# A change to a kernel

A Trainium2 kernel in raw Bass. Each change is traced through the code before it is run; then its result is given, and at the end why.

## The inputs

The reference program's inputs, by name, type and shape:

~~~text
x: float32 [2, 256, 128]
ctx_1024: float32 [2, 512, 128]
g_xattn: float32 [1]
g_ffn: float32 [1]
L0_xattn_Wq1: float32 [128, 512]
L0_xattn_Wk1: float32 [128, 512]
L0_xattn_Wv1: float32 [128, 512]
L0_xattn_Wk2: float32 [128, 512]
L0_xattn_Wv2: float32 [128, 512]
L0_xattn_Wo: float32 [512, 128]
L0_xattn_bo: float32 [128]
L0_ffn_gate_w: float32 [128, 8]
L0_ffn_gate_b: float32 [8]
L0_ffn_w1: float32 [8, 128, 512]
L0_ffn_b1: float32 [8, 512]
L0_ffn_w2: float32 [8, 512, 128]
L0_ffn_b2: float32 [8, 128]
L0_ffn_ws1: float32 [128, 512]
L0_ffn_bs1: float32 [512]
L0_ffn_ws2: float32 [512, 128]
L0_ffn_bs2: float32 [128]
~~~

## The kernel

This version passes the check below. Parts that the changes do not touch are left out, as marked.

~~~python
from contextlib import ExitStack
from math import log
import concourse.bass as bass
from concourse import mybir
F32 = mybir.dt.float32
F16 = mybir.dt.float16
ALU = mybir.AluOpType
ACT = mybir.ActivationFunctionType
AX_X = mybir.AxisListType.X
P = 128
B = 2
T1 = 256
T2 = 512
D = 128
HEADS = 8
DH = 64
INNER = HEADS * DH
PAIRS = HEADS // 2
KEYS = T1 + T2
KT = KEYS // P
QT = T1 // P
NT = B * QT
NH = B * HEADS
E = 8
NE = E + 1
HID = 512
HC = HID // P
NW = 6
WK2, WK1, WQ, WV2, WV1, WO = range(NW)
RING = 7
EORDER = [E] + list(range(E))
EPS = 1e-5
S_ACTV = 64.0
S_W = 1024.0
# ... lines 35 to 39 left out
PICKED = 3.0e38
KT2 = 2
UPP = KT // KT2
NPAIR = B * PAIRS
NU = NPAIR * UPP
RINGP = 7
RINGE = 3
CHUNK0 = -(UPP + 1)
DOUBLE0 = 15
FFN0 = NU
NF = B * NE
# ... lines 51 to 60 stand in the diff
    p, c = divmod(s - CHUNK0, UPP)
    return (p, c) if 0 <= p < NPAIR else None
def shift_of(s):
    p, r = divmod(s + 1, UPP)
    return p if r == 0 and 0 <= p < NPAIR else None
def values_of(s):
    if s >= NU + 1:
        return NH - 2 + s - (NU + 1) if s <= NU + 2 else None
    p, r = divmod(s - (UPP + 2), UPP)
# ... lines 70 to 77 stand in the diff
    3: [(("v", 0, 5), 7)],
    4: [(("k", 0, 3), 4), (("q", 3), 7)],
# ... lines 80 to 87 left out
}
PLACED = PRE + [it for s in sorted(LATE) for it in LATE[s]]
# ... lines 90 to 96 stand in the diff
def items_at(s):
    if s >= 0:
        return late_items(s - 1)
    return [n for r in range(CHUNK0, 0) for n in late_items(r)] if s == -1 else []
def banks_of(n):
    return {BANK[n], BANK[n] + 1} if ITEMS[n][0] == "k" else {BANK[n]}
def before(n, banks):
    return max([m + 1 for m in range(n) if banks_of(m) & set(banks)], default=0)
# ... lines 105 to 111 stand in the diff
def score_buf(u):
    return 0 if u < DOUBLE0 else (u - DOUBLE0 + 1) % 2
def score_before(u):
    return max([v + 1 for v in range(u) if score_buf(v) == score_buf(u)], default=0)
LO_LAST = NU - 1
HB = 3
# ... lines 118 to 127 stand in the diff
        if s == BIAS_STEP:
            uses.append(("b1", 0))
        for b, t in tail_of(s):
# ... lines 131 to 136 stand in the diff
    with stack:
        def sb(name, shape, dt):
            return stack.enter_context(nc.sbuf_tensor(name, shape, dt))
        def sem(name):
            return stack.enter_context(nc.semaphore(name))
# ... lines 142 to 147 left out
        wf = sb("wf", [P, 2, NE, 2, 512], F16)
# ... lines 149 to 151 left out
        hid = prob[:, 0:2, :]
        hid_hi = kflat[:, 0:HB * HC * T1].rearrange("p (u n) -> p u n", u=HB)
        hid_lo = kflat[:, HB * HC * T1:2 * HB * HC * T1].rearrange("p (u n) -> p u n", u=HB)
# ... lines 155 to 163 left out
        part = sb("part", [P, 2, 2, 2, QT], F32)
# ... lines 165 to 171 left out
        acc = sb("acc", [P, NT, D], F32)
# ... lines 173 to 178 left out
        b2_rows = sb("b2_rows", [NE, D], F32)
# ... lines 180 to 197 left out
        first = sb("first", [P, NT, E], F32)
# ... lines 199 to 201 left out
        gsum = sb("gsum", [P, NT], F32)
        gtop = sb("gtop", [P, NT, 2], F32)
        comb = sb("comb", [P, NT, NE], F32)
        comb_s = sb("comb_s", [P, NT, NE], F32)
        combT = cT[0:NE, 0, :].bitcast(F32)
# ... lines 207 to 212 stand in the diff
        o_ps = banks[:, 6, 0:QT * (DH + 1)].rearrange("p (q d) -> p q d", q=QT)
# ... lines 214 to 220 stand in the diff
        ld_w = [sem(f"ld_w{w}") for w in range(NW)]
        ld_f = [sem(f"ld_f{j}") for j in range(NE)]
# ... lines 223 to 232 left out
        item_ps = sem("item_ps")
        item_hi, item_lo = sem("item_hi"), sem("item_lo")
        max_ps = sem("max_ps")
        part_done = sem("part_done")
# ... lines 237 to 248 left out
        misc_done = sem("misc_done")
        pick_done, gate_done, gate_sum = sem("pick_done"), sem("gate_done"), sem("gate_sum")
# ... lines 251 to 256 stand in the diff
        hh_done, hl_done = sem("hh_done"), sem("hl_done")
        hd_done = sem("hd_done")
        y_ps = sem("y_ps")
        y_done = sem("y_done")
        stored = sem("stored")
        x_d = x.rearrange("b (t p) d -> p (b t) d", p=P)
        ctx_d = ctx_in.rearrange("b (t p) d -> b p t d", p=P)
        out_d = out.rearrange("b (t p) d -> b p t d", p=P)
# ... lines 265 to 268 left out
        def ring_f(j):
            return ring[:, (3 + j) % RING]
# ... lines 271 to 282 left out
        def _(sp):
            def load_a(w):
# ... lines 285 to 288 left out
                else:
                    sp.dma_start(dst, w_d[w]).then_inc(ld_w[w], 16)
            def load_f(j):
                e = EORDER[j]
                slot = ring_f(j)
                src1, src2 = (ws1, ws2) if e == E else (w1[e], w2[e])
# ... lines 295 to 302 stand in the diff
            sp.dma_start(x_sb[:, :, :], x_d).then_inc(ld_x, 16)
            sp.dma_start(ctx_sb[0], ctx_d[0]).then_inc(ld_ctx[0], 16)
            for w in (WK2, WK1, WQ):
                load_a(w)
            sp.dma_start(gates[:, 0:1], g_xattn.partition_broadcast(P)).then_inc(ld_small, 16)
            sp.dma_start(gates[:, 1:2], g_ffn.partition_broadcast(P)).then_inc(ld_small, 16)
            sp.dma_start(bo_sb[:, :], bo.partition_broadcast(P)).then_inc(ld_bo, 16)
# ... lines 310 to 313 left out
            sp.dma_start(ctx_sb[1], ctx_d[1]).then_inc(ld_ctx[1], 16)
            sp.dma_start(gb[:, :], gate_b.partition_broadcast(P)).then_inc(ld_rows, 16)
            sp.dma_start(gw[:, :], gate_w).then_inc(ld_rows, 16)
            sp.dma_start(b1_rows[0:E * HC, :], b1.rearrange("e (c p) -> (e c) p", p=P)).then_inc(ld_rows, 16)
            sp.dma_start(b1_rows[E * HC:, :], bs1.rearrange("(c p) -> c p", p=P)).then_inc(ld_rows, 16)
            sp.dma_start(b2_rows[0:E, :], b2).then_inc(ld_rows, 16)
# ... lines 320 to 329 stand in the diff
            def link(ins):
                nonlocal n
                n += 1
                ins.then_inc(pool_chain, 1)
                pool.wait_ge(pool_chain, n)
# ... lines 335 to 355 left out
            def early_hi(j):
                pool.wait_ge(ld_f[j], 32)
                nc.gpsimd.tensor_tensor(wf[:, 0, EORDER[j], :, :].rearrange("p a n -> p (a n)"),
                                        ring_f(j).rearrange("p a n -> p (a n)"),
                                        c_sw[:, :].broadcast_to([P, 2 * 512]), ALU.mult).then_inc(e_hi, 1)
            def early_scaled(j):
                src = ring_f(j).rearrange("p a n -> p (a n)")
                pool.wait_ge(e_hi, j + 1)
                nc.gpsimd.tensor_tensor(src, src, c_sw[:, :].broadcast_to([P, 2 * 512]), ALU.mult).then_inc(e_scaled, 1)
            def early_lo(j):
                pool.wait_ge(e_scaled, j + 1)
                nc.gpsimd.tensor_tensor(wf[:, 1, EORDER[j], :, :].rearrange("p a n -> p (a n)"),
                                        ring_f(j).rearrange("p a n -> p (a n)"),
                                        wf[:, 0, EORDER[j], :, :].rearrange("p a n -> p (a n)"),
                                        ALU.subtract).then_inc(e_lo, 1)
            def lo_by_pool(w):
                n = BY_POOL.index(w)
                pool.wait_ge(wp_hi, n + 1)
                pool.wait_ge(wp_scaled, n + 1)
                nc.gpsimd.tensor_tensor(wa[:, 1, w, :], ring_a(w), wa[:, 0, w, :], ALU.subtract).then_inc(wp_lo, 1)
            def add_bias():
                pool.wait_ge(tanh_done, 1)
                pool.wait_ge(ld_bo, 16)
                link(nc.gpsimd.tensor_scalar(bo_sb[:, :], bo_sb[:, :], gates[:, 2:3], None, ALU.mult))
# ... lines 380 to 390 stand in the diff
                nc.gpsimd.tensor_tensor(p_lo[:, u % RINGP, :, :].rearrange("p a n -> p (a n)"), prob[:, u % RINGE, :],
                                        p_hi[:, u % RINGP, :, :].rearrange("p a n -> p (a n)"),
                                        ALU.subtract).then_inc(pl_done, 1)
# ... lines 394 to 413 stand in the diff
                        at = slice(QT * b, QT * b + QT)
                        pool.wait_ge(var_ready, 2 + b)
                        link(nc.gpsimd.tensor_scalar(vare[:, t:t + QT], mv[:, t:t + QT, 1], EPS, None, ALU.add))
                        link(nc.gpsimd.tensor_tensor(rstd[:, t:t + QT], vare[:, t:t + QT], c_mhalf[:, t:t + QT],
                                                     ALU.pow))
                        link(nc.gpsimd.tensor_scalar(away[:, 0, at], mv[:, t:t + QT, 0], -1.0, None, ALU.mult))
                        nc.gpsimd.tensor_tensor(away[:, 1, at], away[:, 0, at], rstd[:, t:t + QT],
                                                ALU.mult).then_inc(rstd_ready, 1)
                    if s == TAIL_GATE:
                        at = slice(QT * b, QT * b + QT)
                        pool.wait_ge(pick_done, b + 1)
                        link(nc.gpsimd.tensor_tensor(gdiff[:, at], top8[:, at, 1], top8[:, at, 0], ALU.subtract))
                        link(nc.gpsimd.tensor_tensor(gexp[:, at], c_e[:, :], gdiff[:, at], ALU.pow))
                        for t in range(QT * b, QT * b + QT):
                            link(nc.gpsimd.tensor_scalar(first[:, t, :], logit[:, t, 0:E], top8[:, t, 0:1],
                                                         gexp[:, t:t + 1], ALU.is_equal, ALU.max))
# ... lines 430 to 442 stand in the diff
                act.wait_ge(ld_w[w], 16)
                nc.scalar.activation(wa[:, 0, w, :], ring_a(w), ACT.Copy, scale=S_W).then_inc(w_hi, 1)
            def tanh_gates():
                act.wait_ge(ld_small, 32)
                nc.scalar.activation(gates[:, 2:4], gates[:, 0:2], ACT.Tanh).then_inc(tanh_done, 1)
                act.wait_ge(tanh_done, 1)
                nc.scalar.activation(scales[:, 0:1], gates[:, 2:3], ACT.Copy,
                                     scale=1.0 / (S_ACTV * S_W)).then_inc(scales_done, 1)
                nc.scalar.activation(scales[:, 1:2], gates[:, 3:4], ACT.Copy, scale=1.0 / S_W).then_inc(scales_done, 1)
            def scaled_for_pool(w):
                act.wait_ge(ld_w[w], 16)
                nc.scalar.activation(wa[:, 0, w, :], ring_a(w), ACT.Copy, scale=S_W).then_inc(wp_hi, 1)
                act.wait_ge(wp_hi, BY_POOL.index(w) + 1)
                nc.scalar.activation(ring_a(w), ring_a(w), ACT.Copy, scale=S_W).then_inc(wp_scaled, 1)
            def item_of(n):
                item = ITEMS[n]
                for w in SPLIT_BY_ACT.get(n, []):
                    split_a(w)
                act.wait_ge(item_ps, n + 1)
                src = item_out(n)
                kind = item[0]
                if kind == "tx":
                    dst, s = xT[:, 0, :], S_ACTV
                elif kind == "tc":
                    dst, s = cT[:, 0, item[1] * T2:(item[1] + 1) * T2], S_ACTV
                elif kind == "k":
                    _, b, p = item
                    dst, s = k_nat[:, 0, b, p, :], 1.0 / S_W
                elif kind == "q":
                    dst, s = q_nat[:, 0, :, item[1], :], 1.0 / S_W
                    src = src.rearrange("p (b n) -> p b n", b=B)
                else:
                    _, b, t = item
                    dst, s = v_hi[:, b * KT + t, :, 0:DH], 1.0 / S_W
                    src = src.rearrange("p (h d) -> p h d", d=DH)
# ... lines 478 to 486 stand in the diff
                    act.wait_ge(pl_done, u - RINGE + 1)
                nc.scalar.activation(prob[:, u % RINGE, :], units(u).rearrange("p a n -> p (a n)"), ACT.Exp,
                                     scale=DH ** -0.5 / S_SCORE).then_inc(exp_done, 1)
            def make_hi(u):
                act.wait_ge(exp_done, u + 1)
                if u >= RINGP:
                    act.wait_ge(pv_ps, 2 * QT * ((u - RINGP) // UPP + 1))
                nc.scalar.activation(p_hi[:, u % RINGP, :, :].rearrange("p a n -> p (a n)"), prob[:, u % RINGE, :],
                                     ACT.Copy).then_inc(ph_act, 1)
# ... lines 496 to 500 left out
            def combine(b):
                act.wait_ge(gate_sum, b + 1)
                tiles = slice(QT * b, QT * b + QT)
                for t in range(QT * b, QT * b + QT):
                    nc.scalar.activation(comb[:, t, 0:E], first[:, t, :], ACT.Identity,
                                         scale=gtop[:, t, 0:1]).then_inc(comb_part, 1)
                act.wait_ge(comb_part, QT * (b + 1))
                nc.scalar.activation(comb_s[:, tiles, :], comb[:, tiles, :], ACT.Identity,
                                     scale=scales[:, 1:2]).then_inc(comb_ready, 1)
            for i in range(CHUNK0, STEPS):
# ... lines 511 to 517 stand in the diff
                        act.wait_ge(misc_ps, MISC[(s, b)] + 1)
                        t = QT * b + s
                        nc.scalar.activation(oT[:, 0, t, :], tail_bank(b, s), ACT.Copy,
                                             scale=S_ACTV).then_inc(misc_hi, 1)
                    if s == TAIL_X:
                        act.wait_ge(misc_ps, MISC[(s, b)] + 1)
                        nc.scalar.activation(x2h[:, 0, b * T1:(b + 1) * T1], misc[:, 0:T1], ACT.Copy,
                                             scale=S_ACTV).then_inc(misc_hi, 1)
# ... lines 526 to 536 stand in the diff
                if 0 <= k < NF:
                    e = EORDER[k % NE]
                    if k < 2:
                        act.wait_ge(pl_done, NU - 2 + k)
                    else:
                        act.wait_ge(hl_done, k - 1)
                        if shared(k - 1) > 0:
                            act.wait_ge(hd_done, shared(k - 1))
                    for c in range(HC):
                        act.wait_ge(h_ps, HC // 2 * k + c // 2 + 1)
                        nc.scalar.activation(hid[:, k % 2, c * T1:(c + 1) * T1],
# ... lines 548 to 553 stand in the diff
                    nc.scalar.activation(wf[:, 0, EORDER[j], :, :], ring_f(j), ACT.Copy, scale=S_W).then_inc(f_hi, 1)
        @block.vector
        def _(dve):
# ... lines 557 to 564 left out
            def link(ins):
                mark(ins)
                settle()
# ... lines 568 to 588 left out
            def split_a(w):
                dve.wait_ge(w_hi, SPLIT_AT[w])
                nc.vector.scalar_tensor_tensor(out=wa[:, 1, w, :], in0=ring_a(w), scalar=S_W, in1=wa[:, 0, w, :],
                                               op0=ALU.mult, op1=ALU.subtract).then_inc(w_lo, 1)
            def item_of(n):
                item = ITEMS[n]
                if item[0] == "tx":
                    normalise_rows(x_sb, 0, NT, 1)
                for w in SPLIT_BEFORE.get(n, []):
                    split_a(w)
                dve.wait_ge(item_hi, n + 1)
                src = item_out(n)
                kind = item[0]
                if kind == "tx":
                    dst, hi, s = xT[:, 1, :], xT[:, 0, :], S_ACTV
                elif kind == "tc":
                    cols = slice(item[1] * T2, (item[1] + 1) * T2)
                    dst, hi, s = cT[:, 1, cols], cT[:, 0, cols], S_ACTV
                elif kind == "k":
                    _, b, p = item
                    dst, hi, s = k_nat[:, 1, b, p, :], k_nat[:, 0, b, p, :], 1.0 / S_W
                elif kind == "q":
                    dst, hi, s = q_nat[:, 1, :, item[1], :], q_nat[:, 0, :, item[1], :], 1.0 / S_W
                    src = src.rearrange("p (b n) -> p b n", b=B)
                else:
                    t = item[1] * KT + item[2]
                    dst, hi, s = v_lo[:, t, :, :], v_hi[:, t, :, 0:DH], 1.0 / S_W
                    src = src.rearrange("p (h d) -> p h d", d=DH)
                nc.vector.scalar_tensor_tensor(out=dst, in0=src, scalar=s, in1=hi, op0=ALU.mult,
                                               op1=ALU.subtract).then_inc(item_lo, 1)
# ... lines 619 to 630 stand in the diff
            def whole_max(p):
                if p == 0:
                    dve.wait_ge(consts, 4)
                dve.wait_ge(part_done, UPP * (p + 1))
# ... lines 635 to 648 left out
            def normalise(j):
                b, h = divmod(j, HEADS)
                settle()
                nc.vector.tensor_tensor(o_sb[:, QT * b:QT * b + QT, h * DH:(h + 1) * DH], o_ps[:, :, 0:DH],
                                        rsum[:, j, :].unsqueeze(2).broadcast_to([P, QT, DH]),
                                        ALU.mult).then_inc(o_done, 1)
# ... lines 655 to 666 stand in the diff
                cols = slice(b * T1, (b + 1) * T1)
                dve.wait_ge(misc_ps, MISC[(s, b)] + 1)
                if s in (TAIL_O0, TAIL_O1, TAIL_X):
# ... lines 670 to 686 left out
                elif s == TAIL_GATE:
                    nc.vector.tensor_tensor(logit[:, tiles, 0:E], misc[:, 0:QT * E].rearrange("p (t e) -> p t e", e=E),
                                            gb[:, :].unsqueeze(1).broadcast_to([P, QT, E]),
                                            ALU.add).then_inc(misc_done, 1)
                    dve.wait_ge(misc_done, MISC[(s, b)] + 1)
# ... lines 692 to 695 left out
                    for t in range(QT * b, QT * b + QT):
                        last = nc.vector.match_replace(marked[:, t, :], pick8[:, t, :], logit[:, t, :], PICKED)
                        if t < QT * b + QT - 1:
# ... lines 699 to 708 stand in the diff
            def last_lo(u):
                dve.wait_ge(ph_act, u + 1)
# ... lines 711 to 729 stand in the diff
                    for n in items_at(i):
# ... lines 731 to 738 stand in the diff
                    reciprocals(values_of(i))
                    normalise(values_of(i))
                if chunk_of(i) is not None:
                    p, c = chunk_of(i)
# ... lines 743 to 748 stand in the diff
                k = i - FFN0 - 3
                if 0 <= k < NF:
                    b, e = k // NE, EORDER[k % NE]
                    dve.wait_ge(y_ps, k + 1)
                    if k % NE == 0:
                        dve.wait_ge(comb_ready, b + 1)
                    for t in range(QT):
                        if k >= 1:
                            dve.wait_ge(y_done, QT * (k - 1) + t + 1)
                        nc.vector.scalar_tensor_tensor(
# ... lines 759 to 773 stand in the diff
        @block.tensor
        def _(pe):
            def three(dst, w, a, start=True, stop=True):
# ... lines 777 to 785 left out
            def keep_warm(n, bank):
                for _ in range(n):
                    nc.tensor.matmul(banks[:, bank, 0:256], zeros[:, 0:P], zeros[:, :],
                                     start=True, stop=True)
# ... lines 790 to 792 left out
            def read_out(n):
                if n > 0:
                    pe.wait_ge(item_lo, n)
            def item_of(n):
                item = ITEMS[n]
                kind = item[0]
                dst = item_out(n)
                read_out(before(n, banks_of(n)))
                if kind == "tx":
                    keep_warm(WARM_LAYERNORM, 6)
                    for t in range(NT):
                        pe.wait_ge(xn_ready, t + 1)
                        last = nc.tensor.transpose(dst[:, t * P:(t + 1) * P], xn[:, t, :], ident[:, :])
                elif kind == "tc":
                    b = item[1]
                    pe.wait_ge(ld_ctx[b], 16)
                    for t in range(T2 // P):
                        last = nc.tensor.transpose(dst[:, t * P:(t + 1) * P], ctx_sb[b][:, t, :],
                                                   ident[:, :])
                elif kind == "k":
                    _, b, p = item
                    pair = slice(p * P, (p + 1) * P)
                    wait_split(pe, WK2)
                    pe.wait_ge(item_lo, ITEMS.index(("tc", b)) + 1)
                    three(dst[:, 0:T2], w_pair(WK2, pair), c_pair(slice(b * T2, (b + 1) * T2)))
                    wait_split(pe, WK1)
                    pe.wait_ge(item_lo, ITEMS.index(("tx", 0)) + 1)
                    last = three(dst[:, T2:KEYS], w_pair(WK1, pair), x_pair(slice(b * T1, (b + 1) * T1)))
                elif kind == "q":
                    p = item[1]
                    wait_split(pe, WQ)
                    last = three(dst, w_pair(WQ, slice(p * P, (p + 1) * P)), x_pair(slice(0, B * T1)))
                else:
                    _, b, t = item
                    if t < T2 // P:
                        wait_split(pe, WV2)
                        pe.wait_ge(item_lo, ITEMS.index(("tc", b)) + 1)
                        last = three(dst, c_pair(ctx_cols(b, t)), w_pair(WV2, slice(0, INNER)))
                    else:
                        wait_split(pe, WV1)
                        at = b * T1 + (t - T2 // P) * P
                        last = three(dst, x_pair(slice(at, at + P)), w_pair(WV1, slice(0, INNER)))
# ... lines 835 to 841 stand in the diff
            def k_of(p, half, hl, cols):
                b, pp = divmod(p, PAIRS)
                return k_nat[DH * half:DH * half + DH, hl, b, pp, cols]
            def max_chunk(p, c):
# ... lines 846 to 858 stand in the diff
                        for half in range(2):
                            last = nc.tensor.matmul(banks[:, half, q * T1:(q + 1) * T1],
                                                    q_of(p, half, 0, slice(q * P, q * P + P)),
                                                    k_of(p, half, 0, slice(T2, KEYS)), start=True, stop=True)
                last.then_inc(max_ps, 1)
# ... lines 864 to 868 left out
            def scores(u):
                p, third = divmod(u, UPP)
                b, pp = divmod(p, PAIRS)
                if score_before(u) > 0:
# ... lines 873 to 880 stand in the diff
                         for n in range(KT2) for half in range(2)]
# ... lines 882 to 890 stand in the diff
                if u == 0:
                    pe.wait_ge(consts, 5)
                if third == 0:
                    pe.wait_ge(shift_done, p + 1)
                for n, half, cols, keys in tiles:
                    rows = slice(DH * half, DH * half + DH)
# ... lines 897 to 907 stand in the diff
                if j == 0:
                    read_out(before(NI, [6]))
                else:
                    pe.wait_ge(o_done, j)
                if h == 0:
                    pe.wait_ge(item_lo, items_ready(*[("v", b, t) for t in range(KT)]))
                for q in range(QT):
                    for t in range(KT):
# ... lines 916 to 921 left out
                        cols = slice(t % KT2 * T1 + q * P, t % KT2 * T1 + q * P + P)
# ... lines 923 to 926 left out
                        last = nc.tensor.matmul(o_ps[:, q, :], pl, vh, start=False, stop=(t == KT - 1),
# ... lines 928 to 935 stand in the diff
                        last = nc.tensor.transpose(tail_bank(b, s)[:, c * P:(c + 1) * P],
                                                   o_sb[:, QT * b + s, c * P:(c + 1) * P], ident[:, :])
                elif s == TAIL_WO:
                    wait_split(pe, WO)
                    for q in range(QT):
                        t = QT * b + q
                        for c in range(INNER // P):
                            cols = slice(c * P, (c + 1) * P)
                            last = three(misc[:, q * D:(q + 1) * D], (oT[:, 0, t, cols], oT[:, 1, t, cols]),
                                         w_pair(WO, cols), start=(c == 0), stop=(c == INNER // P - 1))
                elif s == TAIL_X:
                    pe.wait_ge(xn_ready, NT + QT * (b + 1))
                    for q in range(QT):
                        last = nc.tensor.transpose(misc[:, q * P:(q + 1) * P], xn[:, QT * b + q, :], ident[:, :])
                elif s == TAIL_GATE:
                    pe.wait_ge(ld_rows, 96)
                    for q in range(QT):
                        at = b * T1 + q * P
                        last = nc.tensor.matmul(misc[:, q * E:(q + 1) * E], x2T[:, at:at + P], gw[:, :],
                                                start=True, stop=True)
# ... lines 956 to 967 stand in the diff
                if 0 <= i < NU:
                    scores(i)
                k = i - FFN0
                if 0 <= k < NF:
                    b, e = k // NE, EORDER[k % NE]
                    if k == 0:
                        pe.wait_ge(part_done, UPP * NPAIR)
                    if k == 1:
# ... lines 976 to 983 stand in the diff
                        pe.wait_ge(misc_done, MISC[(TAIL_X, b)] + 1)
                    tok = slice(b * T1, (b + 1) * T1)
                    for c in range(HC):
                        cols = slice(c * P, (c + 1) * P)
                        last = three(span(2 * (k % 2), HC * T1)[:, c * T1:(c + 1) * T1],
                                     (wf[:, 0, e, 0, cols], wf[:, 1, e, 0, cols]),
                                     (x2h[:, 0, tok], x2h[:, 1, tok]))
                        if c % 2 == 1:
                            last.then_inc(h_ps, 1)
# ... lines 993 to 996 left out
                if chunk_of(i) is not None:
                    max_chunk(*chunk_of(i))
# ... lines 999 to 1005 stand in the diff
                    pe.wait_ge(hl_done, k + 1)
                    if k >= 2:
                        pe.wait_ge(y_done, QT * (k - 1))
                    for q in range(QT):
                        for c in range(HC):
                            if q == 0 and c == HC // 2 and k in SHARED_LO:
                                pe.wait_ge(hd_done, shared(k) + 1)
                            at = c * T1 + q * P
                            cols = slice(c * P, (c + 1) * P)
                            last = three(banks[:, 4 + k % 2, q * D:(q + 1) * D],
                                         (hid_hi[:, k % HB, at:at + P], hid_lo[:, k % HB, at:at + P]),
                                         (wf[:, 0, e, 1, cols], wf[:, 1, e, 1, cols]),
                                         start=(c == 0), stop=(c == HC - 1))
# ... lines 1019 to 1025 stand in the diff
                    tail(b, s)
_INS = ['x', 'ctx_1024', 'g_xattn', 'g_ffn', 'L0_xattn_Wq1', 'L0_xattn_Wk1', 'L0_xattn_Wv1', 'L0_xattn_Wk2',
# ... lines 1028 to 1048 left out
~~~

## The check

Each version is built for the chip and then run in the instruction-level simulator with its race detector on. The run must end, and the outputs must be finite and agree with the reference within bounds. A version can fail by a data race, a semaphore race, a deadlock, NaN or inf, wrong values, a read of memory that it has not written, or a refusal by the build. The simulator fills memory that was never written with NaN and refuses most reads of bytes that still belong to an earlier tile.

## Change 1, to the kernel above

~~~diff
--- before.py
+++ after.py
@@ -51,10 +51,14 @@
 STEPS = FFN0 + NF + 4
 BIAS_STEP = 13
 EARLY = 3
+EARLY_HI_STEP = (4, 6)
+EARLY_LO_STEP = (6, 9)
 FSPLIT0 = FFN0 - EARLY
 TAIL_O0, TAIL_O1, TAIL_WO, TAIL_X, TAIL_GATE, TAIL_COMB, TAIL_B2 = TAIL_STAGES = range(7)
-TAIL_STEP = [dict(zip(TAIL_STAGES, (16, 17, 19, 22, 23, 25, 26))),
-             dict(zip(TAIL_STAGES, (27, 27, 28, 30, 31, 33, 34)))]
+TAIL_STEP = [dict(zip(TAIL_STAGES, (16, 17, 19, 22, 23, 28, 29))),
+             dict(zip(TAIL_STAGES, (27, 27, 28, 31, 32, 36, 37)))]
+COMB_STEP = [26, 35]
+IN_BANK6 = [(TAIL_O1, 1), (TAIL_COMB, 0), (TAIL_B2, 0)]
 def tail_of(s):
     return [(b, t) for b in range(B) for t in TAIL_STAGES if TAIL_STEP[b][t] == s]
 def chunk_of(s):
@@ -70,8 +74,8 @@
     return 2 * p + r if p >= 0 and r < 2 and p < NPAIR - 1 else None
 PRE = [(("tc", 0), 0), (("tx", 0), 2), (("k", 0, 0), 4), (("q", 0), 6)]
 LATE = {
-    -4: [(("k", 0, 1), 4)],
-    -3: [(("q", 1), 7)],
+    -3: [(("k", 0, 1), 4)],
+    -2: [(("q", 1), 7)],
     0: [(("k", 0, 2), 4), (("q", 2), 7)],
     1: [(("v", 0, 0), 4), (("v", 0, 1), 5), (("v", 0, 2), 7)],
     2: [(("v", 0, 3), 4), (("v", 0, 4), 5)],
@@ -90,7 +94,7 @@
 ITEMS = [it for it, _ in PLACED]
 BANK = [bank for _, bank in PLACED]
 NI = len(ITEMS)
-WARM_START, WARM_LAYERNORM, WARM_MAX, WARM_STEP = 14, 9, 4, (2, 4, 8, 0)
+WARM_START, WARM_LAYERNORM, WARM_MAX, WARM_STEP = 14, 9, 4, (0, 2, 12, 0)
 def late_items(s):
     n = len(PRE) + sum(len(LATE[r]) for r in LATE if r < s)
     return list(range(n, n + len(LATE.get(s, []))))
@@ -105,7 +109,7 @@
 def items_ready(*items):
     return max(ITEMS.index(it) for it in items) + 1
 SPLIT_BEFORE = {1: [WK2, WK1], 2: [WQ]}
-SPLIT_BY_ACT = {1: [WK2, WK1]}
+SPLIT_BY_ACT = {1: [WK2, WK1, WQ]}
 SPLIT_ORDER = [WK2, WK1, WQ, WV2, WV1, WO]
 BY_POOL = [WV2, WV1, WO]
 SPLIT_AT = {w: sum(1 for v in SPLIT_ORDER[:SPLIT_ORDER.index(w) + 1] if v not in BY_POOL) for w in SPLIT_ORDER}
@@ -118,10 +122,11 @@
 SHARED_LO = range(NF - 1, NF)
 def shared(k):
     return sum(1 for m in SHARED_LO if m < k)
-def hi_count(k):
-    return k + shared(k)
-def hid_parts(k):
-    return [(0, HC // 2), (HC // 2, HC)] if k in SHARED_LO else [(0, HC)]
+HI_BY_ACT = 7
+def hi_of_dve(k):
+    return (0, HC // 2) if k >= HI_BY_ACT else (0, HC)
+def lo_of_pool(k):
+    return (0, HC // 2) if k in SHARED_LO else (0, HC)
 def plan_misc():
     uses = []
     for s in range(STEPS):
@@ -131,6 +136,8 @@
             uses.append((t, b))
     return {u: n for n, u in enumerate(uses)}
 MISC = plan_misc()
+def same_bank_before(use):
+    return max([n + 1 for u, n in MISC.items() if n < MISC[use] and (u in IN_BANK6) == (use in IN_BANK6)], default=0)
 def block_kernel(nc, x, ctx_in, g_xattn, g_ffn, Wq1, Wk1, Wv1, Wk2, Wv2, Wo, bo,
                  gate_w, gate_b, w1, b1, w2, b2, ws1, bs1, ws2, bs2, out):
     stack = ExitStack()
@@ -207,6 +214,8 @@
         banks = stack.enter_context(nc.psum_tensor("banks", [P, 8, 512], F32))
         def span(first, n):
             return banks[:, first:first + 2, :].rearrange("p a n -> p (a n)")[:, 0:n]
+        def max_bank(p, c):
+            return 2 if (p, c) == (0, 1) else 0
         def units(u):
             first = 2 + 2 * score_buf(u)
             return banks[:, first:first + 2, :]
@@ -214,7 +223,7 @@
         shift_ps_rows = banks[:, 6, 512 - P:]
         misc = banks[:, 7, :]
         def tail_bank(b, s):
-            return banks[:, 6, :] if (b, s) == (1, TAIL_O1) else misc
+            return banks[:, 6, :] if (s, b) in IN_BANK6 else misc
         ld_x, ld_small, ld_bo, ld_rows = sem("ld_x"), sem("ld_small"), sem("ld_bo"), sem("ld_rows")
         ld_ctx = [sem(f"ld_ctx{b}") for b in range(B)]
         wp_hi, wp_scaled, wp_lo = sem("wp_hi"), sem("wp_scaled"), sem("wp_lo")
@@ -251,6 +260,8 @@
         comb_part, comb_ready = sem("comb_part"), sem("comb_ready")
         scales_done = sem("scales_done")
         e_scaled, e_hi, e_lo = sem("e_scaled"), sem("e_hi"), sem("e_lo")
+        ed_lo = sem("ed_lo")
+        hh_act = sem("hh_act")
         f_hi, f_lo = sem("f_hi"), sem("f_lo")
         h_ps = sem("h_ps")
         gelu_done = sem("gelu_done")
@@ -295,8 +306,10 @@
                 if RING - 3 <= j < RING:
                     for w in SPLIT_ORDER[2 * (j - (RING - 3)):2 * (j - (RING - 3)) + 2]:
                         wait_split(sp, w)
-                elif j >= RING:
-                    sp.wait_ge(e_lo, j - RING + 1)
+                elif j == RING:
+                    sp.wait_ge(e_lo, 1)
+                elif j > RING:
+                    sp.wait_ge(ed_lo, j - RING)
                 sp.dma_start(slot[:, 0, :], src1).then_inc(ld_f[j], 16)
                 sp.dma_start(slot[:, 1, :].rearrange("p (c n) -> p c n", n=D),
                              src2.rearrange("(c p) n -> p c n", p=P)).then_inc(ld_f[j], 16)
@@ -320,10 +333,12 @@
             sp.dma_start(b2_rows[E:, :], bs2.rearrange("(a n) -> a n", a=1)).then_inc(ld_rows, 16)
             for j in range(1, NE):
                 load_f(j)
-            for b in range(B):
-                sp.wait_ge(y_done, QT * NE * (b + 1))
-                sp.dma_start(out_d[b], acc[:, QT * b:QT * b + QT, :]).then_inc(stored, 16)
-            sp.wait_ge(stored, 16 * B)
+            sp.wait_ge(y_done, QT * NE)
+            sp.dma_start(out_d[0], acc[:, 0:QT, :]).then_inc(stored, 16)
+            for t in range(QT):
+                sp.wait_ge(y_done, QT * (NF - 1) + t + 1)
+                sp.dma_start(out_d[1][:, t, :], acc[:, QT + t, :]).then_inc(stored, 16)
+            sp.wait_ge(stored, 16 * (1 + QT))
         @block.gpsimd
         def _(pool):
             n = 0
@@ -380,11 +395,9 @@
                 pool.wait_ge(xn_ready, NT)
                 for t in range(NT):
                     nc.gpsimd.tensor_tensor(x_sb[:, t, :], x_sb[:, t, :], bo_sb[:, :], ALU.add).then_inc(xb_done, 1)
-            add_bias()
             early_hi(0)
+            lo_by_pool(WV2)
             early_scaled(0)
-            early_lo(0)
-            lo_by_pool(WV2)
             lo_by_pool(WV1)
             def prob_lo(u):
                 pool.wait_ge(ph_act, u + 1)
@@ -394,20 +407,23 @@
             for i in range(STEPS):
                 if 0 <= i - 1 < LO_LAST:
                     prob_lo(i - 1)
+                if i == 1:
+                    early_lo(0)
                 if i == 2:
                     lo_by_pool(WO)
                 if i == 3:
-                    early_hi(1)
-                if i == 5:
-                    early_scaled(1)
-                if i == 7:
-                    early_lo(1)
-                if i == 8:
-                    early_hi(2)
-                if i == 10:
-                    early_scaled(2)
-                if i == 12:
-                    early_lo(2)
+                    add_bias()
+                if i in EARLY_HI_STEP:
+                    early_hi(EARLY_HI_STEP.index(i) + 1)
+                k = i - FFN0 - 1
+                if 0 <= k < NF:
+                    pool.wait_ge(hh_done, k + 1)
+                    if k >= HI_BY_ACT and k not in SHARED_LO:
+                        pool.wait_ge(hh_act, k - HI_BY_ACT + 1)
+                    c0, c1 = lo_of_pool(k)
+                    cols = slice(c0 * T1, c1 * T1)
+                    nc.gpsimd.tensor_tensor(hid_lo[:, k % HB, cols], hid[:, k % 2, cols], hid_hi[:, k % HB, cols],
+                                            ALU.subtract).then_inc(hl_done, 1)
                 for b, s in tail_of(i - 1):
                     if s == TAIL_WO:
                         t = NT + QT * b
@@ -430,13 +446,6 @@
                         link(nc.gpsimd.tensor_scalar(mask[:, at, :], marked[:, at, 0:E], PICKED, None, ALU.is_equal))
                         nc.gpsimd.tensor_tensor(first[:, at, :], first[:, at, :], mask[:, at, :],
                                                 ALU.mult).then_inc(gate_done, 1)
-                k = i - FFN0 - 1
-                if 0 <= k < NF:
-                    pool.wait_ge(hh_done, hi_count(k) + 1)
-                    c0, c1 = hid_parts(k)[0]
-                    cols = slice(c0 * T1, c1 * T1)
-                    nc.gpsimd.tensor_tensor(hid_lo[:, k % HB, cols], hid[:, k % 2, cols], hid_hi[:, k % HB, cols],
-                                            ALU.subtract).then_inc(hl_done, 1)
         @block.scalar
         def _(act):
             def split_a(w):
@@ -478,9 +487,7 @@
                 nc.scalar.activation(dst, src, ACT.Copy, scale=s).then_inc(item_hi, 1)
             for n in range(len(PRE)):
                 item_of(n)
-                if n == 1:
-                    split_a(WQ)
-                    tanh_gates()
+            tanh_gates()
             def exp_unit(u):
                 act.wait_ge(score_ps, u + 1)
                 if u >= RINGE:
@@ -511,7 +518,7 @@
                 for b in range(B):
                     if i == TAIL_STEP[b][TAIL_X]:
                         normal_rows(b)
-                    if i == TAIL_STEP[b][TAIL_COMB]:
+                    if i == COMB_STEP[b]:
                         combine(b)
                 for b, s in tail_of(i - 1):
                     if s in (TAIL_O0, TAIL_O1):
@@ -526,11 +533,12 @@
                 if 0 <= i < NU:
                     exp_unit(i)
                     make_hi(i)
-                if i == -1:
-                    scaled_for_pool(WV2)
-                    scaled_for_pool(WV1)
                 for n in late_items(i):
                     item_of(n)
+                if i == -3:
+                    scaled_for_pool(WV2)
+                if i == -2:
+                    scaled_for_pool(WV1)
                 if i == 1:
                     scaled_for_pool(WO)
                 k = i - FFN0
@@ -548,6 +556,11 @@
                                              span(2 * (k % 2), HC * T1)[:, c * T1:(c + 1) * T1], ACT.Gelu,
                                              bias=b1T[:, e * HC + c:e * HC + c + 1],
                                              scale=1.0 / (S_ACTV * S_W)).then_inc(gelu_done, 1)
+                    if k >= HI_BY_ACT:
+                        act.wait_ge(y_ps, k - HB + 1)
+                        act.wait_ge(gelu_done, HC * (k + 1))
+                        cols = slice(HC // 2 * T1, HC * T1)
+                        nc.scalar.activation(hid_hi[:, k % HB, cols], hid[:, k % 2, cols], ACT.Copy).then_inc(hh_act, 1)
                 j = i - FSPLIT0
                 if EARLY <= j < NE:
                     act.wait_ge(ld_f[j], 32)
@@ -619,12 +632,13 @@
             nc.vector.memset(zeros[:, :], 0.0).then_inc(zeros_ready, 1)
             dve.wait_ge(ld_x, 16)
             row_statistics(x_sb, 0, NT)
-            for n in range(len(PRE)):
+            for n in range(len(PRE) - 1):
                 item_of(n)
             def part_max(p, c):
                 dve.wait_ge(max_ps, UPP * p + c + 1)
                 if c < QT:
-                    src, dst = banks[:, 0:2, :], part[:, p % 2, 0, :, c]
+                    first = max_bank(p, c)
+                    src, dst = banks[:, first:first + 2, :], part[:, p % 2, 0, :, c]
                 else:
                     src, dst = banks[:, 0:2, :].rearrange("p h (q n) -> p h q n", q=QT), part[:, p % 2, 1, :, :]
                 nc.vector.tensor_reduce(dst, src, AX_X, ALU.max).then_inc(part_done, 1)
@@ -655,12 +669,11 @@
             def lo_of_misc(dst, hi, n, src=misc):
                 nc.vector.scalar_tensor_tensor(out=dst, in0=src[:, 0:n], scalar=S_ACTV, in1=hi, op0=ALU.mult,
                                                op1=ALU.subtract).then_inc(misc_done, 1)
-            def tail_first(b, s):
+            def gate_sums(b):
                 tiles = slice(QT * b, QT * b + QT)
-                if s == TAIL_COMB:
-                    dve.wait_ge(gate_done, b + 1)
-                    link(nc.vector.tensor_reduce(gsum[:, tiles], first[:, tiles, :], AX_X, ALU.add))
-                    nc.vector.reciprocal(gtop[:, tiles, 0], gsum[:, tiles]).then_inc(gate_sum, 1)
+                dve.wait_ge(gate_done, b + 1)
+                link(nc.vector.tensor_reduce(gsum[:, tiles], first[:, tiles, :], AX_X, ALU.add))
+                nc.vector.reciprocal(gtop[:, tiles, 0], gsum[:, tiles]).then_inc(gate_sum, 1)
             def tail(b, s):
                 nonlocal n_mhi
                 tiles = slice(QT * b, QT * b + QT)
@@ -699,10 +712,12 @@
                             mark(last)
                     last.then_inc(pick_done, 1)
                 elif s == TAIL_COMB:
-                    nc.vector.tensor_copy(combT[:, cols], misc[0:NE, 0:T1]).then_inc(misc_done, 1)
+                    nc.vector.tensor_copy(combT[:, cols], tail_bank(b, s)[0:NE, 0:T1]).then_inc(misc_done, 1)
                 elif s == TAIL_B2:
+                    if TAIL_STEP[b][s] + 1 > FFN0 + 3:
+                        dve.wait_ge(y_done, QT * (TAIL_STEP[b][s] + 1 - FFN0 - 3))
                     nc.vector.scalar_tensor_tensor(
-                        out=acc[:, tiles, :].rearrange("p t d -> p (t d)"), in0=misc[:, 0:QT * D],
+                        out=acc[:, tiles, :].rearrange("p t d -> p (t d)"), in0=tail_bank(b, s)[:, 0:QT * D],
                         scalar=gates[:, 3:4], in1=acc[:, tiles, :].rearrange("p t d -> p (t d)"),
                         op0=ALU.mult, op1=ALU.add).then_inc(misc_done, 1)
                     dve.wait_ge(misc_done, MISC[(s, b)] + 1)
@@ -711,19 +726,26 @@
                 nc.vector.tensor_tensor(p_lo[:, u % RINGP, :, :].rearrange("p a n -> p (a n)"), prob[:, u % RINGE, :],
                                         p_hi[:, u % RINGP, :, :].rearrange("p a n -> p (a n)"),
                                         ALU.subtract).then_inc(pd_done, 1)
+            def expert_lo(j):
+                e = EORDER[j]
+                return nc.vector.scalar_tensor_tensor(
+                    out=wf[:, 1, e, :, :].rearrange("p a n -> p (a n)"),
+                    in0=ring_f(j).rearrange("p a n -> p (a n)"), scalar=S_W,
+                    in1=wf[:, 0, e, :, :].rearrange("p a n -> p (a n)"),
+                    op0=ALU.mult, op1=ALU.subtract)
             for i in range(CHUNK0, STEPS):
-                if i - 1 == LO_LAST:
-                    last_lo(LO_LAST)
                 k = i - FFN0 - 1
                 if 0 <= k < NF:
                     if k >= HB:
                         dve.wait_ge(y_ps, k - HB + 1)
-                    for c0, c1 in hid_parts(k):
-                        dve.wait_ge(gelu_done, HC * k + c1)
+                    c0, c1 = hi_of_dve(k)
+                    dve.wait_ge(gelu_done, HC * k + c1)
+                    cols = slice(c0 * T1, c1 * T1)
+                    nc.vector.tensor_copy(hid_hi[:, k % HB, cols], hid[:, k % 2, cols]).then_inc(hh_done, 1)
+                    if k in SHARED_LO:
+                        c0, c1 = HC // 2, HC
                         cols = slice(c0 * T1, c1 * T1)
-                        nc.vector.tensor_copy(hid_hi[:, k % HB, cols], hid[:, k % 2, cols]).then_inc(hh_done, 1)
-                    if k in SHARED_LO:
-                        dve.wait_ge(hh_done, hi_count(k + 1))
+                        dve.wait_ge(hh_act, k - HI_BY_ACT + 1)
                         nc.vector.tensor_tensor(hid_lo[:, k % HB, cols], hid[:, k % 2, cols],
                                                 hid_hi[:, k % HB, cols], ALU.subtract).then_inc(hd_done, 1)
                 if i >= 0:
@@ -731,8 +753,11 @@
                         item_of(n)
                 for b, s in tail_of(i - 1):
                     tail(b, s)
-                for b, s in tail_of(i):
-                    tail_first(b, s)
+                for b in range(B):
+                    if i == COMB_STEP[b]:
+                        gate_sums(b)
+                if i - 1 == LO_LAST:
+                    last_lo(LO_LAST)
                 if shift_of(i) is not None:
                     shift_out(shift_of(i))
                 if values_of(i) is not None:
@@ -743,6 +768,8 @@
                     part_max(p, c)
                     if c == UPP - 1:
                         whole_max(p)
+                    if (p, c) == (0, UPP - 1):
+                        item_of(len(PRE) - 1)
                 if i < 0:
                     for n in items_at(i):
                         item_of(n)
@@ -759,15 +786,14 @@
                             out=acc[:, QT * b + t, :], in0=banks[:, 4 + k % 2, t * D:(t + 1) * D],
                             scalar=comb_s[:, QT * b + t, e:e + 1], in1=acc[:, QT * b + t, :],
                             op0=ALU.mult, op1=ALU.add).then_inc(y_done, 1)
+                if i in EARLY_LO_STEP:
+                    j = EARLY_LO_STEP.index(i) + 1
+                    dve.wait_ge(e_hi, j + 1)
+                    expert_lo(j).then_inc(ed_lo, 1)
                 j = i - FSPLIT0 - 1
                 if EARLY <= j < NE:
                     dve.wait_ge(f_hi, j - EARLY + 1)
-                    e = EORDER[j]
-                    nc.vector.scalar_tensor_tensor(
-                        out=wf[:, 1, e, :, :].rearrange("p a n -> p (a n)"),
-                        in0=ring_f(j).rearrange("p a n -> p (a n)"), scalar=S_W,
-                        in1=wf[:, 0, e, :, :].rearrange("p a n -> p (a n)"),
-                        op0=ALU.mult, op1=ALU.subtract).then_inc(f_lo, 1)
+                    expert_lo(j).then_inc(f_lo, 1)
                 if i == BIAS_STEP:
                     dve.wait_ge(misc_ps, MISC[("b1", 0)] + 1)
                     nc.vector.tensor_copy(b1T[:, :], misc[:, 0:NE * HC]).then_inc(misc_done, 1)
@@ -835,7 +861,7 @@
                 last.then_inc(item_ps, 1)
             for n in range(len(PRE)):
                 item_of(n)
-            keep_warm(WARM_MAX, 2)
+            keep_warm(WARM_MAX, 6)
             def q_of(p, half, hl, cols):
                 b, pp = divmod(p, PAIRS)
                 return q_nat[DH * half:DH * half + DH, hl, b, pp, cols]
@@ -846,13 +872,17 @@
                 b, pp = divmod(p, PAIRS)
                 if c == 0:
                     pe.wait_ge(item_hi, items_ready(("k", b, pp), ("q", pp)))
-                if p == 0 and c == 0:
+                if (p, c) == (0, 0):
                     read_out(before(NI, [0, 1]))
+                elif (p, c) == (0, 1):
+                    read_out(before(len(PRE), [2, 3]))
+                elif (p, c) == (0, 2):
+                    pe.wait_ge(part_done, 1)
                 else:
                     pe.wait_ge(part_done, UPP * p + c)
                 if c < QT:
                     for half in range(2):
-                        last = nc.tensor.matmul(banks[:, half, :], q_of(p, half, 0, slice(c * P, c * P + P)),
+                        last = nc.tensor.matmul(banks[:, max_bank(p, c) + half, :], q_of(p, half, 0, slice(c * P, c * P + P)),
                                                 k_of(p, half, 0, slice(0, T2)), start=True, stop=True)
                 else:
                     for q in range(QT):
@@ -873,8 +903,8 @@
                     pe.wait_ge(exp_done, score_before(u))
                 else:
                     read_out(before(NI, [2 + 2 * score_buf(u), 3 + 2 * score_buf(u)]))
-                if third == 0:
-                    pe.wait_ge(item_lo, items_ready(("k", b, pp), ("q", pp)))
+                if u == 0:
+                    pe.wait_ge(part_done, 2)
                 dst = units(u)
                 every = slice(0, T1)
                 tiles = [(n, half, slice(n * T1, (n + 1) * T1), slice((KT2 * third + n) * P, (KT2 * third + n + 1) * P))
@@ -882,9 +912,13 @@
                 for n, half, cols, keys in tiles:
                     nc.tensor.matmul(dst[:, half, cols], k_of(p, half, 0, keys), q_of(p, half, 0, every),
                                      start=(n == 0), stop=False)
+                if third == 0:
+                    pe.wait_ge(item_lo, items_ready(("k", b, pp)))
                 for n, half, cols, keys in tiles:
                     nc.tensor.matmul(dst[:, half, cols], k_of(p, half, 1, keys), q_of(p, half, 0, every),
                                      start=False, stop=False)
+                if third == 0:
+                    pe.wait_ge(item_lo, items_ready(("q", pp)))
                 for n, half, cols, keys in tiles:
                     nc.tensor.matmul(dst[:, half, cols], k_of(p, half, 0, keys), q_of(p, half, 1, every),
                                      start=False, stop=False)
@@ -897,11 +931,11 @@
                     last = nc.tensor.matmul(dst[:, half, cols], ones_row[rows, :], shift[rows, p % 2, :],
                                             start=False, stop=(n == KT2 - 1))
                 last.then_inc(score_ps, 1)
-            def bank7_free(use):
-                if MISC[use] == 0:
+            def bank_free(use):
+                if same_bank_before(use) > 0:
+                    pe.wait_ge(misc_done, same_bank_before(use))
+                elif use not in IN_BANK6:
                     read_out(before(NI, [7]))
-                else:
-                    pe.wait_ge(misc_done, MISC[use])
             def values(j):
                 p, half = divmod(j, 2)
                 b, h = divmod(j, HEADS)
@@ -928,8 +962,7 @@
                                                 skip_group_check=True)
                     last.then_inc(pv_ps, 1)
             def tail(b, s):
-                if (b, s) != (1, TAIL_O1):
-                    bank7_free((s, b))
+                bank_free((s, b))
                 if s in (TAIL_O0, TAIL_O1):
                     pe.wait_ge(o_done, HEADS * (b + 1))
                     for c in range(INNER // P):
@@ -956,12 +989,12 @@
                 elif s == TAIL_COMB:
                     pe.wait_ge(comb_ready, b + 1)
                     for q in range(QT):
-                        last = nc.tensor.transpose(misc[0:NE, q * P:(q + 1) * P], comb[:, QT * b + q, :],
+                        last = nc.tensor.transpose(tail_bank(b, s)[0:NE, q * P:(q + 1) * P], comb[:, QT * b + q, :],
                                                    ident[:, :])
                 else:
                     for q in range(QT):
                         at = b * T1 + q * P
-                        last = nc.tensor.matmul(misc[:, q * D:(q + 1) * D], combT[:, at:at + P], b2_rows[:, :],
+                        last = nc.tensor.matmul(tail_bank(b, s)[:, q * D:(q + 1) * D], combT[:, at:at + P], b2_rows[:, :],
                                                 start=True, stop=True)
                 last.then_inc(misc_ps, 1)
             for i in range(CHUNK0, STEPS):
@@ -976,8 +1009,10 @@
                         pe.wait_ge(exp_done, NU)
                     if k >= 2:
                         pe.wait_ge(gelu_done, HC * (k - 1))
-                    if k < EARLY:
-                        pe.wait_ge(e_lo, k + 1)
+                    if k == 0:
+                        pe.wait_ge(e_lo, 1)
+                    elif k < EARLY:
+                        pe.wait_ge(ed_lo, k)
                     elif k < NE:
                         pe.wait_ge(f_lo, k - EARLY + 1)
                     if k % NE == 0:
@@ -999,7 +1034,7 @@
                 for n in late_items(i):
                     item_of(n)
                 if i < 0:
-                    keep_warm(WARM_STEP[i - CHUNK0], 2)
+                    keep_warm(WARM_STEP[i - CHUNK0], 6)
                 k = i - FFN0 - 2
                 if 0 <= k < NF:
                     e = EORDER[k % NE]
@@ -1019,7 +1054,7 @@
                     last.then_inc(y_ps, 1)
                 if i == BIAS_STEP:
                     pe.wait_ge(ld_rows, 96)
-                    bank7_free(("b1", 0))
+                    bank_free(("b1", 0))
                     nc.tensor.transpose(misc[:, 0:NE * HC], b1_rows[:, :],
                                         ident[0:NE * HC, 0:NE * HC]).then_inc(misc_ps, 1)
                 for b, s in tail_of(i):
~~~

### Trace

1. The hunks, in order.
- Constants: new EARLY_HI/LO_STEP and COMB_STEP; later TAIL_STEP; IN_BANK6 holds (TAIL_O1,1), (TAIL_COMB,0), (TAIL_B2,0).
- LATE: k(0,1) and q(1) move to steps -3 and -2. WARM_STEP becomes (0, 2, 12, 0).
- SPLIT_BY_ACT gains WQ. HI_BY_ACT, `hi_of_dve` and `lo_of_pool` replace the part lists. `same_bank_before` is new.
- `max_bank` puts max chunk (0,1) in banks 2 and 3. `tail_bank` follows IN_BANK6.
- Semaphores `ed_lo` and `hh_act` are new. Ring loads j > 7 wait on `ed_lo`. The second output store is split per tile.
- Pool: `add_bias` and the early splits move; the lo of hid moves ahead of the tails.
- ACT: `tanh_gates`, `combine` and `scaled_for_pool` move; ACT makes half of hid_hi for k >= 7.
- DVE: the last PRE item moves after `part_max(0, 2)`; `gate_sums`, `expert_lo` and the B2 wait are new.
- PE: `keep_warm` targets bank 6 instead of 2 after PRE and in the negative steps; waits in `max_chunk`, `scores` and `tail` change.

2. Numbers: KT=6, UPP=3, NPAIR=8, NU=FFN0=24, NF=18, STEPS=46, CHUNK0=-4. Chunks: i=-4 is (0,0), -3 is (0,1), -2 is (0,2), -1 is (1,0).

3. Tail banks. MISC order: b1 0, O0,0 1, O1,0 2, WO,0 3, X,0 4, GATE,0 5, O0,1 6, O1,1 7, COMB,0 8, WO,1 9, B2,0 10, X,1 11, GATE,1 12, COMB,1 13, B2,1 14. Does WO,1 read oT before the lo of O1,1? Its own wait on `misc_done` is only >= 7. At step 28 `tail_of` gives (0, COMB) first, which waits `misc_done` >= 8 on the same PE queue, so WO,1 comes after it. B2,0 waits 9, which covers the combT copy. O1,1 in bank 6 takes `pe.wait_ge(o_done, HEADS * (b + 1))`, 16, after the last normalise.

4. acc under the later B2. For b=0 the DVE runs it at i=30 and waits `y_done` >= 6; k=0..2 supplied 6 at i=27..29. For b=1, i=38 waits 22, and k=0..10 supplied 22. It then waits on its own `misc_done`. The store of tile t waits 35 or 36, the count of k=17. These counts agree.

5. COMB_STEP: Pool raises `gate_done` at i=24 and 33, DVE waits it at 26 and 35 and raises `gate_sum`, which ACT waits at the same steps, and `comb_ready` is needed at 27 and 36. No cycle appears.

6. Expert splits. Pool raises `e_hi` to 2 and 3 at steps 4 and 6; DVE waits these at 6 and 9 and raises `ed_lo` to 1 and 2. `ring_f(1)` stays unscaled, and `expert_lo` multiplies by S_W itself. Load j=8 uses slot (3+8)%7=4, that of j=1, and waits `ed_lo` >= 1. Load j=7 reuses slot 3 after `e_lo` 1. PE at k=1 and 2 waits `ed_lo` 1 and 2. Each reuse has its wait.

7. hid halves. For k=7 DVE copies columns of c 0..1 and ACT those of c 2..3; Pool waits `hh_done` 8 and `hh_act` 1. For k=17 Pool subtracts the first half, and DVE waits `hh_act` 11 for the second. ACT waits `y_ps` k-2 before it overwrites a hid_hi slot. All operands are in SBUF, which Pool can read.

8. Max banks. Chunk (0,1) writes banks 2 and 3 after `read_out(before(len(PRE), [2, 3]))`, which is `item_lo` >= 2. Chunk (0,2) waits `part_done` 1 for banks 0 and 1. `scores(0)` waits `part_done` 2 for banks 2 and 3. In `scores`, the hi reads rest on the `item_hi` wait of `max_chunk`, earlier on PE; the lo reads have `item_lo` waits just before them.

9. The moved `keep_warm`. It runs `nc.tensor.matmul(banks[:, bank, 0:256], zeros[:, 0:P], zeros[:, :], start=True, stop=True)`, so it overwrites 256 columns with zero products. After PRE the call is `keep_warm(WARM_MAX, 6)`, four matmuls into bank 6. Who holds bank 6 then? PRE ends with `(("q", 0), 6)`, and `banks_of` gives {6} for it. The body of `item_out` is left out, but `read_out(before(n, banks_of(n)))` guards the write of `item_out(n)` by this same bank, and q's output of 512 fp32 columns fills one bank.

10. Is anything between the q(0) matmuls and the warm matmuls? `item_of(3)` ends in `last.then_inc(item_ps, 1)`, the loop ends, and `keep_warm(WARM_MAX, 6)` follows with no wait. ACT reads q(0) after `act.wait_ge(item_ps, n + 1)`, that is 4, the increment that the last q matmul gives. The four warm matmuls are already next on PE's queue. The first PE wait that covers ACT's read, `item_hi` in `max_chunk(0, 0)`, comes after them. So PE's writes and ACT's read of bank 6, all four quadrants, are unordered. The Trainium skill's PSUM page says that two engines on one bank and quadrant at once are not arbitrated: they raise a collision error, and readers mostly get wrong data.

11. Does the DVE read add a second case? DVE now takes PRE items 0..2 and reads q(0) only by `item_of(len(PRE) - 1)`, after `part_max(0, 2)` at i=-2. PE meanwhile issues `keep_warm(2, 6)` at i=-3 and `keep_warm(12, 6)` at i=-2. PE's `item_lo` waits up to there: item k(0,1) at i=-3 has `before(4, {4, 5})` = 3, and max chunk (0,1) has 2. None reaches 4, which would mark q(0) as read. So this pair is unordered too, and the zeros would also spoil the lo part.

12. Could the old target have had the same exposure? Bank 2 held the tx item, and k(0,0) waits `item_lo` for tx before PE reaches that call, so the old bank was free. Bank 6 has no such wait. The earlier `keep_warm(WARM_LAYERNORM, 6)` runs in the tx item, before q(0) is produced, and is harmless.

13. Weighing: steps 3 to 8 close. Step 10 is met first, in the prologue, and holds on every schedule, since no semaphore orders PE's warm writes against ACT's read; step 11 repeats it against DVE. Zeroed q values would also make results wrong, but the race detector should report the unordered accesses first. The forecast is a data race on PSUM bank 6.

Verdict before the run: it fails with a data race (chance of passing: 5 in 100).

### Result

The version failed with a data race.

~~~text
PsumBankConflict: PSUM bank conflict (core 0): Activation READ(banks) and the earlier PE WRITE(banks) both use PSUM bank 6, partitions 0-31, and nothing orders them: the earlier instruction is PE instruction #44 and engine Activation is only synchronized with PE instructions through #40.
Prior Instruction I-1278 :  PE Matmult out=[dt.float32@banks_set+3072:[[4096, 128], [1, 256]]] in=[dt.float16@zeros_set:[[256, 128], [1, 256]], dt.float16@zeros_set:[[256, 128], [1, 128]]] start_tensor_calc=True stop_tensor_calc=True tile_size=(128, 128) tile_position=(0, 0) 
Current Instruction I-310 : ACT Activation wait:S[item_ps]>=4 out=[dt.float16@qo_set:[[4096, 128], [1024, 2], [1, 256]]] in=[dt.float32@banks_set+3072:[[4096, 128], [1, 512]], 0, 0.0009765625, 0] func=ActivationFunctionType.Copy  update:S[item_hi]++1
~~~

## Trying a fix

Step 10 found it: the ACT read waiting `item_ps` >= 4 is q(0)'s, and PE #44 is a `keep_warm(WARM_MAX, 6)` write. Bank 7 stays unused until q(1), so warming goes there, ahead of q(1). The shift rows, likely bank 6's next write, get q(0)'s `item_lo` wait.

~~~diff
--- before.py
+++ after.py
@@ -862,5 +862,5 @@
             for n in range(len(PRE)):
                 item_of(n)
-            keep_warm(WARM_MAX, 6)
+            keep_warm(WARM_MAX, 7)
             def q_of(p, half, hl, cols):
                 b, pp = divmod(p, PAIRS)
@@ -999,4 +999,6 @@
                 last.then_inc(misc_ps, 1)
             for i in range(CHUNK0, STEPS):
+                if i == -1:
+                    read_out(len(PRE))
                 if 0 <= i < NU:
                     scores(i)
@@ -1032,8 +1034,8 @@
                 if chunk_of(i) is not None:
                     max_chunk(*chunk_of(i))
+                if i < 0:
+                    keep_warm(WARM_STEP[i - CHUNK0], 7)
                 for n in late_items(i):
                     item_of(n)
-                if i < 0:
-                    keep_warm(WARM_STEP[i - CHUNK0], 6)
                 k = i - FFN0 - 2
                 if 0 <= k < NF:
~~~

All warm writes after PRE now precede q(1) on PE's queue, and its `item_ps` count orders them before both readers of bank 7. The new wait, `item_lo` >= 4 at i=-1, needs only `part_max(0, 2)` and item 3, both fed by work PE issued by i=-2, so no cycle shows in printed lines. The remaining risk is a fault the early stop hid, in the tails, the ring reuse or left-out lines. Chance of passing: 81 in 100.

The patched version passed the check.

The pass confirms that the warm-up race in bank 6 is gone; the patched version was not run on a chip. Moving the writes to bank 7 ahead of q(1) cures that race. "Bank 7 stays unused until q(1)" and the wait at i == -1 rest on left-out lines. That wait was not tested alone and is likely more order than needed. "Needs only `part_max(0, 2)` and item 3" leaves out `whole_max(0)`, which DVE runs between the two and whose body is partly left out; the pass shows that the wait can be met. The twelve filler matmuls at i=-2 now come before q(1) instead of after it.

## Why change 1 failed

The rule is on the Trainium skill's PSUM page: two engines may not access one bank and quadrant at once, and nothing in the hardware arbitrates. A semaphore must order them. Before the change the warm-up used bank 2, and k(0,0) had already waited `item_lo` >= 2 for tx, that bank's last reader.

A chip would be harmed: a collision error and mostly wrong reads, or zeros over the batch 0 half of q(0). The failing version was not run on a chip.

The trace in hindsight. Steps 9 and 10 decided it. Step 11 is partly false: "So this pair is unordered too" does not hold for the two matmuls at i=-3. DVE reads q(0) only after `max_ps` >= 3, which PE raises at i=-2 after those two, so they are ordered before the read and DVE would meet their zeros. Only the twelve at i=-2 are unordered with DVE. Step 11 also omits the `item_lo` wait of `max_chunk(0, 0)`, `before(NI, [0, 1])`. It rests on left-out LATE entries, but a count of 4 or more there would deadlock, since DVE reads q(0) only after `part_max(0, 2)`. The patched version keeps its warm-up out of bank 6 once q(0) is there, and its pass supports steps 3 to 8 in the simulator only. Step 9 leaned on the left-out `item_out`; the message's read of bank 6 confirms it.

To carry over. When filler matmuls are pointed at another PSUM bank, or a bank's last read is moved later, list which result sits in that bank at each filler call and find the PE wait that covers every engine still reading it.
